# A change to a kernel

A Trainium2 kernel in Tile for eight cores. Each change is traced through the code before it is run; then its result is given, and at the end why.

## The reference

~~~python
import numpy as np
import jax
import jax.numpy as jnp
def _softmax(x, axis=-1):
    return jax.nn.softmax(x, axis=axis)
def _gelu(x):
    return jax.nn.gelu(x, approximate=True)
def _silu(x):
    return jax.nn.silu(x)
def _sigmoid(x):
    return jax.nn.sigmoid(x)
def _layernorm(x, axis=-1, eps=1e-05):
    m = jnp.mean(x, axis=axis, keepdims=True)
    v = jnp.var(x, axis=axis, keepdims=True)
    return (x - m) / jnp.sqrt(v + eps)
def _scatter_add(tgt, idx, src, axis=0):
    return tgt.at[idx].add(src)
def _segment_sum(src, seg, n):
    return jax.ops.segment_sum(src, seg, n)
kernel_name = 'mk_xattn_ffn_d1_seqx_r2_265ded'
def setup_float32(seed: int=0):
    np.random.seed(seed)
    _w = jnp.asarray
    def _rec_inputs():
        import jax
        import jax.numpy as jnp
        _rk = jax.random.key(0)
        x = -0.0003929 + 0.9999 * jax.random.normal(jax.random.fold_in(_rk, 1), (2, 2048, 512), jnp.float32)
        _lenS = 2048 - jax.random.randint(jax.random.fold_in(_rk, 7), (2,), 0, max(1, 2048 // 4) + 1, jnp.int32)
        _lenS2 = 77 - jax.random.randint(jax.random.fold_in(_rk, 8), (2,), 0, max(1, 77 // 4) + 1, jnp.int32)
        _ctx_768P = jax.random.normal(jax.random.fold_in(_rk, 11), (2, 16, 384), jnp.float32)
        _ctx_768c = jax.random.dirichlet(jax.random.fold_in(_rk, 511), 0.3 * jnp.ones((16,), jnp.float32), (2, 77))
        _ctx_768t = jnp.einsum('bsk,bkd->bsd', _ctx_768c, _ctx_768P)
        _ctx_768t = _ctx_768t * jax.lax.rsqrt(jnp.mean(jnp.square(_ctx_768t)) + 1e-12) * 0.953939
        ctx_768 = -0.00055796 + 0.999787 * (_ctx_768t + 0.3 * jax.random.normal(jax.random.fold_in(_rk, 611), (2, 77, 384), jnp.float32))
        return (x, ctx_768)
    x, ctx_768 = _rec_inputs()
    def _L0_xattn_setup():
        import jax, jax.numpy as jnp
        import numpy as np
        D = 512
        L = 384
        H = 16
        EPS = 1e-05
        def layer_norm(x, g, b):
            mu = jnp.mean(x, axis=-1, keepdims=True)
            var = jnp.var(x, axis=-1, keepdims=True)
            return (x - mu) * jax.lax.rsqrt(var + EPS) * g + b
        key = jax.random.key(0)
        ks = jax.random.split(key, 8)
        B, T, N = (4, 2048, 256)
        sq = lambda d: 1.0 / np.sqrt(d)
        return {'x': jax.random.normal(ks[0], (B, T, D), jnp.float32), 'xf': jax.random.normal(ks[1], (B, N, L), jnp.float32), 'norm_g': jnp.ones((D,), jnp.float32), 'norm_b': jnp.zeros((D,), jnp.float32), 'tnorm_g': jnp.ones((L,), jnp.float32), 'tnorm_b': jnp.zeros((L,), jnp.float32), 'Wq': jax.random.normal(ks[2], (D, D), jnp.float32) * sq(D), 'bq': jnp.zeros((D,), jnp.float32), 'Wk': jax.random.normal(ks[3], (L, D), jnp.float32) * sq(L), 'bk': jnp.zeros((D,), jnp.float32), 'Wv': jax.random.normal(ks[4], (L, D), jnp.float32) * sq(L), 'bv': jnp.zeros((D,), jnp.float32)}
    _L0_xattn_all = _L0_xattn_setup()
    _L0_xattn_in = {k: v for k, v in _L0_xattn_all.items() if k in ('norm_g', 'norm_b', 'tnorm_g', 'tnorm_b', 'Wq', 'bq', 'Wk', 'bk', 'Wv', 'bv')}
    del _L0_xattn_all
    def _L0_ffn_setup():
        import jax, jax.numpy as jnp
        import numpy as np
        D_MODEL, D_FF, RANK = (512, 2048, 128)
        B, S = (4, 2048)
        key = jax.random.key(0)
        ks = jax.random.split(key, 7)
        return {'x': jax.random.normal(ks[0], (B, S, D_MODEL), dtype=jnp.float32), 'U1': jax.random.normal(ks[1], (D_MODEL, RANK), dtype=jnp.float32) * 0.02, 'V1': jax.random.normal(ks[2], (RANK, D_FF), dtype=jnp.float32) * 0.02, 'b1': jnp.zeros((D_FF,), dtype=jnp.float32), 'U2': jax.random.normal(ks[3], (D_FF, RANK), dtype=jnp.float32) * 0.02, 'V2': jax.random.normal(ks[4], (RANK, D_MODEL), dtype=jnp.float32) * 0.02, 'b2': jnp.zeros((D_MODEL,), dtype=jnp.float32)}
    _L0_ffn_all = _L0_ffn_setup()
    _L0_ffn_in = {k: v for k, v in _L0_ffn_all.items() if k in ('U1', 'V1', 'b1', 'U2', 'V2', 'b2')}
    del _L0_ffn_all
    return {'x': x, 'ctx_768': ctx_768, 'L0_xattn_norm_g': _L0_xattn_in['norm_g'], 'L0_xattn_norm_b': _L0_xattn_in['norm_b'], 'L0_xattn_tnorm_g': _L0_xattn_in['tnorm_g'], 'L0_xattn_tnorm_b': _L0_xattn_in['tnorm_b'], 'L0_xattn_Wq': _L0_xattn_in['Wq'], 'L0_xattn_bq': _L0_xattn_in['bq'], 'L0_xattn_Wk': _L0_xattn_in['Wk'], 'L0_xattn_bk': _L0_xattn_in['bk'], 'L0_xattn_Wv': _L0_xattn_in['Wv'], 'L0_xattn_bv': _L0_xattn_in['bv'], 'L0_ffn_U1': _L0_ffn_in['U1'], 'L0_ffn_V1': _L0_ffn_in['V1'], 'L0_ffn_b1': _L0_ffn_in['b1'], 'L0_ffn_U2': _L0_ffn_in['U2'], 'L0_ffn_V2': _L0_ffn_in['V2'], 'L0_ffn_b2': _L0_ffn_in['b2']}
def reference_float32(x, ctx_768, L0_xattn_norm_g, L0_xattn_norm_b, L0_xattn_tnorm_g, L0_xattn_tnorm_b, L0_xattn_Wq, L0_xattn_bq, L0_xattn_Wk, L0_xattn_bk, L0_xattn_Wv, L0_xattn_bv, L0_ffn_U1, L0_ffn_V1, L0_ffn_b1, L0_ffn_U2, L0_ffn_V2, L0_ffn_b2):
    import jax
    import jax.numpy as jnp
    def _L0_xattn_ref(x, xf, norm_g, norm_b, tnorm_g, tnorm_b, Wq, bq, Wk, bk, Wv, bv):
        import jax, jax.numpy as jnp
        import numpy as np
        D = 512
        L = 384
        H = 16
        EPS = 1e-05
        def layer_norm(x, g, b):
            mu = jnp.mean(x, axis=-1, keepdims=True)
            var = jnp.var(x, axis=-1, keepdims=True)
            return (x - mu) * jax.lax.rsqrt(var + EPS) * g + b
        B, T, _ = x.shape
        N = xf.shape[1]
        hd = D // H
        xn = layer_norm(x, norm_g, norm_b)
        xfn = layer_norm(xf, tnorm_g, tnorm_b)
        q = (xn @ Wq + bq).reshape(B, T, H, hd)
        k = (xfn @ Wk + bk).reshape(B, N, H, hd)
        v = (xfn @ Wv + bv).reshape(B, N, H, hd)
        scores = jnp.einsum('bthd,bnhd->bhtn', q, k) / jnp.sqrt(jnp.float32(hd))
        w = jax.nn.softmax(scores, axis=-1)
        y = jnp.einsum('bhtn,bnhd->bthd', w, v).reshape(B, T, D)
        return y
    def _L0_ffn_ref(x, U1, V1, b1, U2, V2, b2):
        import jax, jax.numpy as jnp
        import numpy as np
        D_MODEL, D_FF, RANK = (512, 2048, 128)
        B, S = (4, 2048)
        P = jnp.einsum('bsd,dr->bsr', x, U1)
        H = jax.nn.gelu(jnp.einsum('bsr,rf->bsf', P, V1) + b1)
        Q = jnp.einsum('bsf,fr->bsr', H, U2)
        return jnp.einsum('bsr,rd->bsd', Q, V2) + b2
    x = x + _L0_xattn_ref(_layernorm(x, axis=-1), ctx_768, L0_xattn_norm_g, L0_xattn_norm_b, L0_xattn_tnorm_g, L0_xattn_tnorm_b, L0_xattn_Wq, L0_xattn_bq, L0_xattn_Wk, L0_xattn_bk, L0_xattn_Wv, L0_xattn_bv)
    x = x + _L0_ffn_ref(_layernorm(x, axis=-1), L0_ffn_U1, L0_ffn_V1, L0_ffn_b1, L0_ffn_U2, L0_ffn_V2, L0_ffn_b2)
    return x
_drawn_inputs = setup_float32
def setup_float32(seed=0):
    import zlib
    import numpy as np
    out = dict(_drawn_inputs(seed))
    spreads = {'L0_xattn_norm_g': (1.0, 0.2),
     'L0_xattn_norm_b': (0.0, 0.476),
     'L0_xattn_tnorm_g': (1.0, 0.2),
     'L0_xattn_tnorm_b': (0.0, 0.1),
     'L0_xattn_bq': (0.0, 0.476),
     'L0_xattn_bk': (0.0, 2.0),
     'L0_xattn_bv': (0.0, 0.1),
     'L0_ffn_b1': (0.0, 0.8),
     'L0_ffn_b2': (0.0, 0.8)}
    factors = {'L0_ffn_U1': 6.289, 'L0_ffn_V1': 6.251, 'L0_ffn_U2': 4.494, 'L0_ffn_V2': 4.735}
    for name, (base, spread) in spreads.items():
        noise = np.random.default_rng([zlib.crc32(name.encode()), seed]).standard_normal(out[name].shape)
        drawn = base * np.exp(spread * noise) if base else spread * noise
        out[name] = jnp.asarray(drawn.astype(out[name].dtype))
    for name, factor in factors.items():
        out[name] = (out[name] * factor).astype(out[name].dtype)
    return out
def setup_inputs():
    return {k: jnp.asarray(v).astype(jnp.bfloat16) for k, v in setup_float32(0).items()}
def reference(**inputs):
    out = reference_float32(**{k: v.astype(jnp.float32) for k, v in inputs.items()})
    return jax.tree.map(lambda v: v.astype(jnp.bfloat16), out)
~~~

## The kernel

This version passes the check below.

~~~python
import ml_dtypes
import numpy as np
import concourse.bass as bass
from concourse import mybir
from concourse.libnrt import PhysicalAddress, get_dma_mask_from_physical, logical_to_physical_core_id
BF = mybir.dt.bfloat16
F32 = mybir.dt.float32
AX = mybir.AxisListType
ALU = mybir.AluOpType
AF = mybir.ActivationFunctionType
ENG = mybir.EngineType
H, HD, N, D, L = 16, 32, 77, 512, 384
HN = H * N
NCH = 10
EPS = 1e-5
PAIRS = 2
TOK = 256
def input_shard_spec():
    return {"x": ("core_a", ("core_b", "hbm"), None), "ctx_768": ("core_a", None, None)}
def _route(arm):
    rank = arm.logical % 8
    root = logical_to_physical_core_id((arm.logical - rank) % 128, arm.node_id_4 & 1, trn_type="TRN2")
    return rank, PhysicalAddress.from_phys(root), get_dma_mask_from_physical(arm.pa.phys % 128, root)
def _arrivals(arm):
    me = arm.pa.phys % 128
    n = 0
    for r in range(1, 8):
        src = logical_to_physical_core_id((arm.logical + r) % 128, arm.node_id_4 & 1, trn_type="TRN2")
        n += bin(get_dma_mask_from_physical(src, me)).count("1")
    return n
def _chunk_heads(c):
    h0 = (128 * c) // N
    h1 = min((128 * c + 127) // N, H - 1)
    return h0, h1 - h0 + 1
def _consts():
    ident = np.eye(128, dtype=np.float32)
    vmask = np.zeros((128, 30), np.float32)
    sel = np.zeros((128, NCH * 128), np.float32)
    for c in range(NCH):
        h0, nh = _chunk_heads(c)
        for p in range(128):
            col = 128 * c + p
            if col < HN:
                vmask[p, 3 * c + col // N - h0] = 1.0
                sel[col // N, col] = -1.0
    rep = np.zeros((128, 3 * N), np.float32)
    for n in range(3 * N):
        rep[n % N, n] = 1.0
    early = np.concatenate([ident, vmask], axis=1)
    late = np.concatenate([sel, rep, np.ones((128, 1), np.float32)], axis=1)[0:N]
    return early.astype(ml_dtypes.bfloat16), late.astype(ml_dtypes.bfloat16)
GSPAN = [(0, 3), (2, 5), (4, 8), (7, 10)]
KW = 564
SEG = [(0, 6), (6, 12), (12, 16)]
def kernel(tc, ins, outs):
    nc = tc.nc
    out = outs[0]
    x = ins["x"]
    ctx = ins["ctx_768"]
    w = {k.replace("L0_xattn_", "").replace("L0_ffn_", "f_"): v for k, v in ins.items()}
    of = out.rearrange("b (c i p) d -> p (b c) i d", p=128, i=4)
    early, late = _consts()
    cst_d = nc.inline_tensor(early, name="kconsts")
    lat_d = nc.inline_tensor(late, name="kconsts2")
    with (
        tc.sbuf_pool(name="const", bufs=1) as cp,
        tc.sbuf_pool(name="work", bufs=2) as wp,
        tc.sbuf_pool(name="small", bufs=6) as sp,
        tc.psum_pool(name="pa", bufs=2) as pa_,
        tc.psum_pool(name="pd", bufs=2) as pd_,
        tc.psum_pool(name="py", bufs=4) as py,
    ):
        class Alternate:
            n = 0
            both = True
            def tile(self, shape, dt, tag, name="pt"):
                p = (pa_, pd_)[self.n % 2] if self.both else pa_
                self.n += 1
                return p.tile(shape, dt, tag=tag, name=name)
        pp = Alternate()
        x_sb = [cp.tile([128, D], BF, name=f"x{i}") for i in range(4)]
        vec1 = cp.tile([18, 128], BF, name="vec1")
        vec2 = cp.tile([16, 128], BF, name="vec2")
        where = {"norm_g": (vec1, 0), "norm_b": (vec1, 4), "tnorm_g": (vec1, 8), "tnorm_b": (vec1, 11), "bq": (vec1, 14), "f_b1": (vec2, 0)}
        def load_vec(eng, nm):
            v, r = where[nm]
            n = w[nm].shape[0] // 128
            eng.dma_start(out=v[r:r + n, :], in_=w[nm].rearrange("(a b) -> a b", b=128))
        ctx_sb = cp.tile([N, L], BF, name="ctx")
        cst = cp.tile([128, 158], BF, name="cst")
        ident = cst[:, 0:128]
        vmask = cst[:, 128:158]
        wk = cp.tile([128, 3, D], BF, name="wk")
        wq = cp.tile([128, 4, D], BF, name="wq")
        wv = cp.tile([128, 3, D], BF, name="wv")
        sel = cp.tile([128, NCH * 128], BF, name="sel")
        rep = cp.tile([N, 3 * N + 1], BF, name="rep")
        bk = cp.tile([1, D], BF, name="bk")
        bv = cp.tile([1, D], BF, name="bv")
        u1 = cp.tile([128, 4, 128], BF, name="u1")
        v1 = cp.tile([128, 2048], BF, name="v1")
        u2 = cp.tile([128, 16, 128], BF, name="u2")
        v2 = cp.tile([128, D], BF, name="v2")
        b2 = cp.tile([128, D], BF, name="b2")
        zero = cp.tile([128, D], BF, name="zero")
        mhalf = cp.tile([128, 3], F32, name="mhalf")
        ones = cp.tile([1, 128], BF, name="ones")
        kz = cp.tile([128, 4 * KW], BF, name="kz")
        xnT = [cp.tile([128, 4, TOK], BF, name=f"xnT{j}") for j in range(PAIRS)]
        xh = [cp.tile([128, D], BF, name=f"xh{i}") for i in range(4)]
        qTs = [cp.tile([128, 4, TOK], BF, name=f"qT{j}") for j in range(PAIRS)]
        ch = cp.tile([N, L], BF, name="ch")
        vblk = cp.tile([128, 30, HD + 1], BF, name="vblk")
        cT = cp.tile([128, 3, N], BF, name="cT")
        vs = cp.tile([N, D], BF, name="vs")
        vcol1 = cp.tile([128, 18], F32, name="vcol1")
        vcol2 = cp.tile([128, 16], F32, name="vcol2")
        x1 = [cp.tile([128, D], BF, name=f"x1_{i}") for i in range(4)]
        xb = [cp.tile([128, D], F32, name=f"xb{i}") for i in range(4)]
        mT = [cp.tile([128, TOK], BF, name=f"mT{j}") for j in range(PAIRS)]
        eT = [cp.tile([128, NCH, TOK], BF, name=f"eT{j}") for j in range(PAIRS)]
        b1z = cp.tile([128, 2048], BF, name="b1z")
        onesq = cp.tile([128, 128], BF, name="onesq")
        u1c = cp.tile([128, 4, 128], BF, name="u1c")
        mean = cp.tile([128, 128], BF, name="mean")
        x1T = [cp.tile([128, 4, 128], BF, name=f"x1T{i}") for i in range(4)]
        pr = [cp.tile([128, 128], BF, name=f"pr{i}") for i in range(4)]
        pT = [cp.tile([128, 128], BF, name=f"pT{i}") for i in range(4)]
        gT = [cp.tile([128, 16, 128], BF, name=f"g{i}") for i in range(4)]
        qF = [cp.tile([128, 128], BF, name=f"qF{i}") for i in range(4)]
        obuf = [cp.tile([128, D], BF, name=f"o{i}") for i in range(4)]
        recv = [cp.tile([128, 8, D], BF, name=f"recv{i}") for i in range(4)]
        def col(nm, k):
            v, r = where[nm]
            return (vcol1 if v is vec1 else vcol2)[:, r + k:r + k + 1]
        def loads():
            sy, ac, po = nc.sync, nc.scalar, nc.gpsimd
            def xl(eng, i):
                eng.dma_start(out=x_sb[i][:], in_=x[0, i * 128:(i + 1) * 128, :])
            xl(sy, 0)
            ac.dma_start(out=ctx_sb[:], in_=ctx[0])
            xl(sy, 1)
            ac.dma_start(out=cst[:], in_=cst_d[:, :])
            load_vec(sy, "norm_g")
            load_vec(sy, "norm_b")
            load_vec(ac, "tnorm_g")
            load_vec(ac, "tnorm_b")
            load_vec(po, "bq")
            po.dma_start(out=bk[:], in_=w["bk"].rearrange("(o d) -> o d", o=1))
            po.dma_start(out=wk[:], in_=w["Wk"].rearrange("(k p) d -> p k d", p=128))
            sy.dma_start(out=wq[:], in_=w["Wq"].rearrange("(k p) d -> p k d", p=128))
            xl(sy, 2)
            xl(sy, 3)
            load_vec(sy, "f_b1")
            sy.dma_start(out=wv[:], in_=w["Wv"].rearrange("(k p) d -> p k d", p=128))
            sy.dma_start(out=bv[:], in_=w["bv"].rearrange("(o d) -> o d", o=1))
            sy.dma_start(out=sel[0:H, :], in_=lat_d[0:H, 0:NCH * 128])
            sy.dma_start(out=rep[:], in_=lat_d[:, NCH * 128:NCH * 128 + 3 * N + 1])
            sy.dma_start(out=u1[:], in_=w["f_U1"].rearrange("(k p) r -> p k r", p=128))
            sy.dma_start(out=v1[:], in_=w["f_V1"][:, :])
            sy.dma_start(out=b2[:], in_=w["f_b2"][:].partition_broadcast(128))
            sy.dma_start(out=u2[:], in_=w["f_U2"].rearrange("(k p) r -> p k r", p=128))
            sy.dma_start(out=v2[:], in_=w["f_V2"][:, :])
        def setup():
            nc.vector.memset(zero[:], 0.0)
            nc.vector.memset(mhalf[:], -0.5)
            nc.vector.memset(ones[:], 1.0)
            nc.vector.memset(mean[:], -1.0 / D)
            nc.vector.memset(sel[:], 0.0)
            nc.vector.memset(kz[:], 0.0)
        def gelu_table():
            nc.scalar.activation(dummy[:], mhalf[:, 0:1], AF.Gelu_apprx_tanh)
        dummy = cp.tile([128, 1], F32, name="dummy")
        def setup2():
            nc.scalar.activation(dummy[:], mhalf[:, 0:1], AF.Exp)
            busy(10)
        def busy(n):
            wu = pp.tile([128, D], F32, tag="a", name="wu")
            for r in range(n):
                nc.tensor.matmul(wu[:], lhsT=zero[:, 0:128], rhs=zero[:], start=True, stop=True)
        def ln_stats(srcs, p, ab):
            n = len(srcs)
            st = sp.tile([128, 3, 6], F32, tag="st", name="st")
            mv = sp.tile([128, 3, 2], F32, tag="mv", name="mv")
            ve = sp.tile([128, 3], F32, tag="ve", name="ve")
            rs = sp.tile([128, 3], F32, tag="rs", name="rs")
            for i, src in enumerate(srcs):
                nc.vector.bn_stats(out=st[:p[i], i, :], in_=src)
            for i in range(n):
                nc.vector.bn_aggr(out=mv[:p[i], i, :], in_=st[:p[i], i, :])
            nc.vector.tensor_scalar(ve[:p[0], 0:n], mv[:p[0], 0:n, 1], ab[0], ab[1], op0=ALU.mult, op1=ALU.add)
            nc.gpsimd.tensor_tensor(rs[:p[0], 0:n], ve[:p[0], 0:n], mhalf[:p[0], 0:n], op=ALU.pow)
            return [(mv[:p[i], i, 0:1], rs[:p[i], i:i + 1]) for i in range(n)]
        def ln_apply(dst, src, mr, eng=None):
            mu, rs = mr
            (eng or nc.vector).tensor_scalar(dst, src, mu, rs, op0=ALU.subtract, op1=ALU.mult)
        XAB = (1.0 + EPS, EPS * EPS)
        def vectors1():
            vps = pp.tile([128, 1024], BF, tag="a")
            nc.tensor.transpose(vps[:, 0:18], vec1[:], ident[0:18, 0:18])
            nc.vector.tensor_copy(vcol1[:], vps[:, 0:18])
        def vectors2():
            vps = pp.tile([128, 1024], BF, tag="a")
            nc.tensor.transpose(vps[:, 0:16], vec2[:], ident[0:16, 0:16])
            nc.vector.tensor_copy(vcol2[:], vps[:, 0:16])
        def xT(j, act):
            for kk in range(2):
                ps = py.tile([128, 4, TOK], BF, tag="y", name="xps")
                for t in range(2):
                    for k in range(2):
                        nc.tensor.transpose(ps[:, k, t * 128:(t + 1) * 128], xh[2 * j + t][:, (2 * kk + k) * 128:(2 * kk + k + 1) * 128], ident)
                for k in range(2 * kk, 2 * kk + 2):
                    if kk in act:
                        nc.scalar.activation(xnT[j][:, k, :], ps[:, k % 2, :], AF.Identity, bias=col("norm_b", k), scale=col("norm_g", k))
                    else:
                        nc.vector.tensor_scalar(xnT[j][:, k, :], ps[:, k % 2, :], col("norm_g", k), col("norm_b", k), op0=ALU.mult, op1=ALU.add)
        def q_proj(j, g):
            ps = py.tile([128, TOK], F32, tag="y", name="qps")
            for k in range(4):
                nc.tensor.matmul(ps[:], lhsT=wq[:, k, g * 128:(g + 1) * 128], rhs=xnT[j][:, k, :], start=(k == 0), stop=(k == 3))
            nc.scalar.activation(qTs[j][:, g, :], ps[:], AF.Identity, bias=col("bq", g), scale=1.0)
        def ctx_T():
            cps = pp.tile([128, 8, 128], BF, tag="a")
            for k in range(3):
                nc.tensor.transpose(cps[:, k, 0:N], ch[:, k * 128:(k + 1) * 128], ident[0:N, 0:N])
            for k in range(3):
                nc.vector.tensor_scalar(cT[:, k, :], cps[:, k, 0:N], col("tnorm_g", k), col("tnorm_b", k), op0=ALU.mult, op1=ALU.add)
        def k_proj():
            kv = kz[:].rearrange("p (g c) -> p g c", c=KW)
            for gg in range(2):
                kps = py.tile([128, 4, 128], F32, tag="y", name="kps")
                for g in range(2):
                    nc.tensor.matmul(kps[:, g, 0:N], lhsT=bk[:, (2 * gg + g) * 128:(2 * gg + g + 1) * 128], rhs=ones[:, 0:N], start=(g == 0), stop=False, skip_group_check=True)
                for g in range(2):
                    for k in range(3):
                        nc.tensor.matmul(kps[:, g, 0:N], lhsT=wk[:, k, (2 * gg + g) * 128:(2 * gg + g + 1) * 128], rhs=cT[:, k, :], start=False, stop=(k == 2), skip_group_check=True)
                for h in range(4):
                    dst = kv[HD * h:HD * h + HD, 2 * gg:2 * gg + 2, N * h:N * h + N]
                    nc.scalar.copy(dst, kps[HD * h:HD * h + HD, 0:2, 0:N])
        def v_proj():
            vp = py.tile([128, D], F32, tag="y", name="vp")
            for k in range(3):
                nc.tensor.matmul(vp[0:N], lhsT=cT[:, k, :], rhs=wv[:, k, :], start=(k == 0), stop=False)
            nc.tensor.matmul(vp[0:N], lhsT=ones[:, 0:N], rhs=bv[:], start=False, stop=True)
            nc.scalar.copy(vs[:], vp[0:N])
        def v_blocks(half):
            ns = 15 - half
            rp = py.tile([128, D], F32, tag="y", name="rp")
            for q in range(5):
                c = 5 * half + q
                h0, _ = _chunk_heads(c)
                nh = min(3, H - h0)
                s = (128 * c) % N
                nc.tensor.matmul(rp[:, 96 * q:96 * q + 32 * nh], lhsT=rep[:, s:s + 128], rhs=vs[:, 32 * h0:32 * (h0 + nh)], start=True, stop=True)
            nc.vector.tensor_tensor(
                vblk[:, 15 * half:15 * half + ns, 0:HD], rp[:, 0:32 * ns].rearrange("p (h d) -> p h d", d=HD),
                vmask[:, 15 * half:15 * half + ns].unsqueeze(2).broadcast_to([128, ns, HD]), op=ALU.mult)
        last_exp = [None]
        mxs = {}
        def s_seg(j, t, q):
            a, b = SEG[q]
            if q == 0:
                mxs[j, t] = sp.tile([128, H], BF, tag="mx", name="mx")
            ps = pp.tile([128, 512], F32, tag="a")
            h = a
            while h < b:
                e = min(b, (h // 4 + 1) * 4)
                g = h // 4
                o = KW * g - 4 * N * g
                nc.tensor.matmul(ps[:, (h - a) * N:(e - a) * N], lhsT=qTs[j][:, g, t * 128:(t + 1) * 128], rhs=kz[:, o + h * N:o + e * N], start=True, stop=True)
                h = e
            nc.vector.reduce_max(out=mxs[j, t][:, a:b], in_=ps[:, 0:(b - a) * N].rearrange("p (h n) -> p h n", n=N), axis=AX.X)
        def max_T(j):
            mp = pp.tile([H, 1024], BF, tag="a")
            for t in range(2):
                nc.tensor.transpose(mp[:, t * 128:(t + 1) * 128], mxs[j, t][:], ident)
            nc.vector.tensor_copy(mT[j][0:H, :], mp[:, 0:TOK])
        def scores_exp(j, c0):
            ps = pp.tile([128, 2, TOK], F32, tag="a")
            for c in (c0, c0 + 1):
                o = ps[:, c - c0]
                first = True
                for g in range(4):
                    a, b = GSPAN[g]
                    if a <= c < b:
                        s = 512 * g + (c - 2 * g) * 128
                        nc.tensor.matmul(o, lhsT=kz[:, s:s + 128], rhs=qTs[j][:, g, :], start=first, stop=False)
                        first = False
                nc.tensor.matmul(o, lhsT=sel[:, c * 128:(c + 1) * 128], rhs=mT[j][:], start=False, stop=True)
            last_exp[0] = nc.scalar.activation(eT[j][:, c0:c0 + 2, :], ps[:], AF.Exp, scale=float(1.0 / np.sqrt(HD)))
        yps = {}
        def pv(i):
            j, t = i // 2, i % 2
            yp = yps[i] = [py.tile([128, 8, HD + 1], F32, tag="y", name=f"yp{hf}") for hf in range(2)]
            started = [False, False]
            for c in range(NCH):
                h0, nh = _chunk_heads(c)
                for hf in range(2):
                    a, b = max(h0, 8 * hf), min(h0 + nh, 8 * hf + 8)
                    if a >= b:
                        continue
                    last = (c == NCH - 1) if hf else (b == 8 and (128 * (c + 1) >= 8 * N))
                    nc.tensor.matmul(
                        yp[hf][:, a - 8 * hf:b - 8 * hf, :].rearrange("p h d -> p (h d)"),
                        lhsT=eT[j][:, c, t * 128:(t + 1) * 128],
                        rhs=vblk[:, 3 * c + a - h0:3 * c + b - h0, :].rearrange("p h d -> p (h d)"),
                        start=not started[hf], stop=last, skip_group_check=True)
                    started[hf] = True
        def recip(i):
            ri = sp.tile([128, H], F32, tag="ri", name="ri")
            for hf in range(2):
                nc.vector.reciprocal(out=ri[:, 8 * hf:8 * hf + 8].unsqueeze(2), in_=yps[i][hf][:, :, HD:HD + 1])
            return ri, wp.tile([128, H, HD], BF, tag="ys", name="ys")
        def scale(i, hf, ry):
            ri, ys = ry
            nc.vector.tensor_tensor(ys[:, 8 * hf:8 * hf + 8, :], yps[i][hf][:, :, 0:HD], ri[:, 8 * hf:8 * hf + 8].unsqueeze(2).broadcast_to([128, 8, HD]), op=ALU.mult)
        def resid(i, ry):
            (nc.gpsimd if i == 3 else nc.vector).tensor_tensor(x1[i][:], ry[1][:].rearrange("p h d -> p (h d)"), x_sb[i][:], op=ALU.add)
        def residual_bias(i):
            nc.gpsimd.tensor_tensor(xb[i][:], x1[i][:], b2[:], op=ALU.add)
        class Stats:
            def __init__(self, src):
                self.src = src
                self.st = sp.tile([128, 6], F32, tag="st1", name="st1")
                self.mv = sp.tile([128, 2], F32, tag="mv1", name="mv1")
                self.ve = sp.tile([128, 1], F32, tag="ve1", name="ve1")
                self.rs = sp.tile([128, 1], F32, tag="rs1", name="rs1")
            def bn(self):
                nc.vector.bn_stats(out=self.st[:], in_=self.src)
            def aggr(self):
                nc.vector.bn_aggr(out=self.mv[:], in_=self.st[:])
            def rstd(self):
                nc.vector.tensor_scalar(self.ve[:], self.mv[:, 1:2], 1.0, EPS, op0=ALU.mult, op1=ALU.add)
                nc.gpsimd.tensor_tensor(self.rs[:], self.ve[:], mhalf[:, 0:1], op=ALU.pow)
        hps = {}
        def center_u1():
            ps = pp.tile([128, 128], F32, tag="a", name="cps1")
            for k in range(4):
                nc.tensor.matmul(ps[:], lhsT=mean[:], rhs=u1[:, k, :], start=(k == 0), stop=(k == 3))
            nc.vector.tensor_tensor(u1c[:], u1[:], ps[:].unsqueeze(1).broadcast_to([128, 4, 128]), op=ALU.add)
        def x1_T(i, eng):
            ps = py.tile([128, 8, 128], BF, tag="y", name="hps")
            for k in range(4):
                nc.tensor.transpose(ps[:, k, :], x1[i][:, k * 128:(k + 1) * 128], ident)
            if eng is nc.scalar:
                nc.scalar.copy(x1T[i][:], ps[:, 0:4, :])
            else:
                nc.vector.tensor_copy(x1T[i][:], ps[:, 0:4, :])
        def p_mm(i, st):
            ps = py.tile([128, 128], F32, tag="y", name="pps")
            for k in range(4):
                nc.tensor.matmul(ps[:], lhsT=x1T[i][:, k, :], rhs=u1c[:, k, :], start=(k == 0), stop=(k == 3))
            nc.vector.tensor_scalar(pr[i][:], ps[:], st.rs[:], None, op0=ALU.mult)
        qps = {}
        def p_T(i):
            ps = py.tile([128, 1024], BF, tag="y", name="pTp")
            nc.tensor.transpose(ps[:, 0:128], pr[i][:], ident)
            nc.vector.tensor_copy(pT[i][:], ps[:, 0:128])
        hd = []
        def hidden_banks():
            pp.both = False
            for d in range(2):
                hd.append(pd_.tile([128, 4, 128], F32, tag="a", name=f"hd{d}"))
                nc.tensor.matmul(hd[d][:].rearrange("p a b -> p (a b)"), lhsT=zero[:, 0:128], rhs=zero[:], start=True, stop=True)
        def seed(q):
            nc.vector.tensor_copy(hd[q // 2][:], vcol2[:, 4 * q:4 * q + 4].unsqueeze(2).broadcast_to([128, 4, 128]))
        def v1_gelu(i, q, mode):
            hp = hd[q // 2] if mode == "D" else pp.tile([128, 4, 128], F32, tag="a", name="hp")
            for f in range(4 * q, 4 * q + 4):
                nc.tensor.matmul(hp[:, f % 4, :], lhsT=v1[:, f * 128:(f + 1) * 128], rhs=pT[i][:], start=(mode != "D"), stop=(mode != "T"), skip_group_check=(mode == "D"))
                if mode == "T":
                    nc.tensor.matmul(hp[:, f % 4, :], lhsT=b1z[:, f * 128:(f + 1) * 128], rhs=onesq[:], start=False, stop=True)
            if mode != "A":
                nc.scalar.activation(gT[i][:, 4 * q:4 * q + 4, :], hp[:], AF.Gelu_apprx_tanh)
            else:
                for f in range(4 * q, 4 * q + 4):
                    nc.scalar.activation(gT[i][:, f, :], hp[:, f % 4, :], AF.Gelu_apprx_tanh, bias=col("f_b1", f), scale=1.0)
        def u2_mm(i, q):
            if q == 0:
                qps[i] = py.tile([128, 128], F32, tag="y", name="qp")
            for f in range(4 * q, 4 * q + 4):
                nc.tensor.matmul(qps[i][:], lhsT=u2[:, f, :], rhs=gT[i][:, f, :], start=(f == 0), stop=(f == 15))
        def q_copy(i):
            nc.vector.tensor_copy(qF[i][:], qps[i][:])
        def v2_out(i):
            op = py.tile([128, D], F32, tag="y", name="op")
            nc.tensor.matmul(op[:], lhsT=qF[i][:], rhs=v2[:], start=True, stop=True)
            nc.vector.tensor_tensor(obuf[i][:], op[:], xb[i][:], op=ALU.add)
        with tc.collective(replica_groups=[list(range(8))], shared_outs=[r[:] for r in recv], sems=4) as cc:
            def send(i):
                for arm in tc.SwitchCoreId([ENG.Pool, ENG.SP], n=256):
                    rank, pa, mask = _route(arm)
                    if rank != 0:
                        cc.remote_dma(recv[i][:, rank, :], obuf[i][:], remote_sem=cc.sems[i], pid=pa.pnc, routing_id=pa.rid, dma_engine_mask=mask)
                    else:
                        if i == 0:
                            cc.wait_entry_barrier(synchronizes=[r[:] for r in recv])
                        cc.wait_inc(cc.sems[i], _arrivals(arm), acquire=[recv[i][:]])
                        nc.sync.dma_start(out=of[:, 0, i], in_=obuf[i][:])
                        nc.sync.dma_start(out=of[:, 1:8, i], in_=recv[i][:, 1:8])
            with tc.manual_schedule(engines={ENG.PE, ENG.Activation, ENG.DVE, ENG.Pool, ENG.SP}):
                setup()
                loads()
                setup2()
                n = ln_stats([x_sb[0][:], x_sb[1][:]], (128, 128), XAB)
                nk = ln_stats([ctx_sb[:]], (N,), (1.0, EPS))
                ln_apply(xh[0][:], x_sb[0][:], n[0])
                ln_apply(xh[1][:], x_sb[1][:], n[1])
                vectors1()
                ln_apply(ch[:], ctx_sb[:], nk[0])
                busy(2)
                xT(0, (0,))
                ctx_T()
                busy(3)
                q_proj(0, 0)
                q_proj(0, 1)
                n = ln_stats([x_sb[2][:], x_sb[3][:]], (128, 128), XAB)
                nc.gpsimd.tensor_copy(vblk[:, :, HD:HD + 1], vmask.unsqueeze(2))
                nc.gpsimd.memset(onesq[:], 1.0)
                nc.gpsimd.memset(b1z[:], 0.0)
                nc.gpsimd.dma_start(out=b1z[0:1, :], in_=w["f_b1"].rearrange("(o d) -> o d", o=1))
                for j in range(PAIRS):
                    nc.gpsimd.memset(mT[j][:], 0.0)
                k_proj()
                q_proj(0, 2)
                ln_apply(xh[2][:], x_sb[2][:], n[0])
                ln_apply(xh[3][:], x_sb[3][:], n[1])
                s_seg(0, 0, 0)
                q_proj(0, 3)
                xT(1, (0, 1))
                s_seg(0, 0, 1)
                s_seg(0, 0, 2)
                s_seg(0, 1, 0)
                s_seg(0, 1, 1)
                v_proj()
                s_seg(0, 1, 2)
                q_proj(1, 0)
                max_T(0)
                q_proj(1, 1)
                scores_exp(0, 0)
                q_proj(1, 2)
                v_blocks(0)
                v_blocks(1)
                q_proj(1, 3)
                center_u1()
                scores_exp(0, 2)
                s_seg(1, 0, 0)
                scores_exp(0, 4)
                s_seg(1, 0, 1)
                s_seg(1, 0, 2)
                scores_exp(0, 6)
                s_seg(1, 1, 0)
                s_seg(1, 1, 1)
                scores_exp(0, 8)
                s_seg(1, 1, 2)
                pv(0)
                pv(1)
                max_T(1)
                ra = recip(0)
                scale(0, 0, ra)
                scale(0, 1, ra)
                scores_exp(1, 0)
                rb = recip(1)
                resid(0, ra)
                sa = Stats(x1[0][:])
                scale(1, 0, rb)
                sa.bn()
                scale(1, 1, rb)
                sa.aggr()
                resid(1, rb)
                sa.rstd()
                scores_exp(1, 2)
                scores_exp(1, 4)
                x1_T(0, nc.scalar)
                sb = Stats(x1[1][:])
                sb.bn()
                scores_exp(1, 6)
                p_mm(0, sa)
                vectors2()
                sb.aggr()
                sb.rstd()
                scores_exp(1, 8)
                x1_T(1, nc.vector)
                gelu_table()
                p_T(0)
                F = (("D", "A", "T", "A"), ("T", "A", "D", "A"), ("D", "A", "D", "A"), ("D", "A", "D", "T"))
                hidden_banks()
                seed(0)
                p_mm(1, sb)
                pv(2)
                v1_gelu(0, 0, F[0][0])
                pv(3)
                v1_gelu(0, 1, F[0][1])
                residual_bias(0)
                residual_bias(1)
                rc = recip(2)
                scale(2, 0, rc)
                scale(2, 1, rc)
                resid(2, rc)
                p_T(1)
                rd = recip(3)
                scale(3, 0, rd)
                scale(3, 1, rd)
                resid(3, rd)
                sc = Stats(x1[2][:])
                sc.bn()
                sc.aggr()
                sc.rstd()
                sd = Stats(x1[3][:])
                seq = [(i, q) for i in range(4) for q in range(4)]
                for n, (i, q) in enumerate(seq):
                    if n + 2 < 16:
                        i2, q2 = seq[n + 2]
                        v1_gelu(i2, q2, F[i2][q2])
                    if n == 4:
                        seed(0)
                        v2_out(0)
                        send(0)
                    if n == 5:
                        p_T(2)
                        sd.bn()
                        sd.aggr()
                        sd.rstd()
                        residual_bias(2)
                        residual_bias(3)
                        seed(2)
                        x1_T(3, nc.vector)
                    if n == 7:
                        p_mm(3, sd)
                    u2_mm(i, q)
                    if q == 3:
                        q_copy(i)
                    if n == 3:
                        p_mm(2, sc)
                    if n == 7:
                        p_T(3)
                        seed(0)
                    if q == 0 and i > 1:
                        v2_out(i - 1)
                        send(i - 1)
                    if n == 0:
                        x1_T(2, nc.vector)
                        seed(2)
                    if n == 9:
                        seed(2)
                v2_out(3)
                send(3)
~~~

## The check

Each version is built for the chip and then run in the instruction-level simulator with its race detector on. The run must end, and the outputs must be finite and agree with the reference within bounds. A version can fail by a data race, a semaphore race, a deadlock, NaN or inf, wrong values, a read of memory that it has not written, or a refusal by the build. The simulator fills memory that was never written with NaN and refuses most reads of bytes that still belong to an earlier tile. Tile gives a tile its slot at its first write; tiles of one tag take their slots in the order in which the code first writes them, while other ready work may be reordered; a deadlock over slots is found when the kernel is built.

## Change 1, to the kernel above

~~~diff
--- before.py
+++ after.py
@@ -508,33 +508,39 @@
                 sc.rstd()
                 sd = Stats(x1[3][:])
                 seq = [(i, q) for i in range(4) for q in range(4)]
-                for n, (i, q) in enumerate(seq):
+                def v1_next(n):
                     if n + 2 < 16:
                         i2, q2 = seq[n + 2]
                         v1_gelu(i2, q2, F[i2][q2])
+                for n, (i, q) in enumerate(seq):
+                    if n not in (8, 9):
+                        v1_next(n)
                     if n == 4:
                         seed(0)
                         v2_out(0)
                         send(0)
                     if n == 5:
                         p_T(2)
+                        seed(2)
                         sd.bn()
+                        x1_T(3, nc.vector)
                         sd.aggr()
                         sd.rstd()
                         residual_bias(2)
                         residual_bias(3)
-                        seed(2)
-                        x1_T(3, nc.vector)
+                    if n == 6:
+                        seed(0)
                     if n == 7:
+                        v1_next(8)
                         p_mm(3, sd)
                     u2_mm(i, q)
                     if q == 3:
                         q_copy(i)
                     if n == 3:
                         p_mm(2, sc)
-                    if n == 7:
+                    if n == 8:
+                        v1_next(9)
                         p_T(3)
-                        seed(0)
                     if q == 0 and i > 1:
                         v2_out(i - 1)
                         send(i - 1)
~~~

### Trace

1. Hunk contents, in order.
 - The loop's head becomes `def v1_next(n)`, called at the top "if n not in (8, 9)". It touches `hd`, the `pa_` tag "a" and `gT`.
 - At n == 5, `seed(2)` and `x1_T(3, nc.vector)` move up among the statistics of `sd` (hd[1], one `py` tile, x1T[3]).
 - At n == 6 there is a new `seed(0)` (hd[0]).
 - At n == 7, `v1_next(8)` precedes `p_mm(3, sd)`.
 - After `u2_mm` at n == 8 come `v1_next(9)` and `p_T(3)`. The `seed(0)` that stood at n == 7 is gone.

2. Does every quarter still run exactly once? `v1_gelu` takes index n+2 with index = 4i+q, and 0 and 1 run before the loop.
 - n=0 gives 2, n=1 gives 3, and so on to n=6 giving 8.
 - n=7 gives 9 at the top, then `v1_next(8)` gives 10. n=8 gives 11 through `v1_next(9)`, and n=9 gives none.
 - n=10 gives 12 and n=13 gives 15. For n=14 and 15 the test `n + 2 < 16` is false.
 Indices 2 to 15 appear once each, in ascending order.

3. Is each `gT` quarter written before `u2_mm` reads it? Index 10 is issued at n=7 and read at n=10. Index 11 is issued at n=8, after `u2_mm(2,0)`, and read at n=11. Index 9 is issued at n=7 and read at n=9. Every other index keeps its distance of two trips, so no read precedes its writer.

4. Does each "D" quarter find its own seed? By F, the D indices are 0, 8, 12 on hd[0] and 6, 10, 14 on hd[1].
 - hd[0]: `seed(0)` before the loop, index 0; `seed(0)` at n=4, index 8 at the top of n=6; `seed(0)` at n=6, which stands after that top call; index 12 at n=10.
 - hd[1]: `seed(2)` at n=0, index 6 at the top of n=4; `seed(2)` at n=5, index 10 at n=7; `seed(2)` at n=9, index 14 at n=12.
 Seeds and uses alternate strictly on both banks. The removed `seed(0)` of n=7 is replaced by the one at n=6, so no bias is doubled or lost.

5. Could the earlier `seed(0)` overwrite hd[0] while index 8's Gelu still reads it, or collide in the bank? The write is `nc.vector.tensor_copy(hd[q // 2][:], ...)` and the read is `nc.scalar.activation(..., hp[:], ...)` on the same tile. Tile tracks that write-after-read and serialises same-bank accesses of two engines, so DVE waits for the Gelu. The same holds for `seed(2)` at n=5 behind index 6's Gelu from n=4.

6. Does accumulation onto a DVE seed still work? The Trainium skill's PSUM page says VectorE writes leave the written-bits alone, and a matmul without the first flag adds where the bit is set. `hidden_banks` sets all 512 columns with a full `start=True` matmul. D matmuls use `start=(mode != "D")`, which is False, and the A and T quarters write `pa_` tiles in other banks. Nothing clears the bits.

7. Operands of the moved FFN steps. `p_T(2)` still precedes index 8. `p_T(3)` at n=8 reads pr[3], written by `p_mm(3, sd)` at n=7, and pT[3] is first needed by index 12 at n=10. `x1_T(3)` reads x1[3], written by `resid(3, rd)` before the loop, and needs no statistic. `sd.rstd()` at n=5 precedes `p_mm(3, sd)`, and bn still precedes aggr.

8. Do the `py` slots close a cycle? New order around the change: op0, qp1 (n=4), pTp2, hps3 (n=5), pps3 (n=7), qp2, pTp3, op1 (n=8).
 - Before qp2, pps3's reader (`tensor_scalar` into pr[3]) and qp1's reader `q_copy(1)` are both written at n=7.
 - pTp2 and hps3 have their DVE copies at n=5.
 With four slots, only qp2 stays open past n=8, until `q_copy(2)` at n=11. Each reused slot's last reader stands earlier in the code. On `pa_`, index 9 and index 11 take tiles whose earlier Gelus are already issued, and index 10 takes none.

9. Can the in-order engines block each other? DVE's `seed(0)` at n=6 waits for ACT index 8, which waits for PE's matmuls, which wait for pT[2] and the n=4 seed, all earlier on DVE. PE's index 10 at n=7 waits for `seed(2)` of n=5, which waits for index 6. PE's `p_T(3)` waits for pr[3], earlier on DVE, and comes after index 11 in PE order. Every edge points back in the code.

10. Names: `v1_next` closes over `seq` and `F`, both assigned before the first call, and its parameter n shadows the loop's n. `send` calls keep their places and order.

11. Weighing: no fault found. The riskiest new access is `seed(0)` at n=6 into hd[0]; the top call `v1_next(n)` of the same trip, printed before it, closes it. The forecast is a pass.

Verdict before the run: it passes the check (chance of passing: 96 in 100).

### Result

The version passed the check.

## Why change 1 passed

A near version gave wrong values:

~~~text
AssertionError: relative error 2.469237e-01 > 2e-2
assert 0.24692367483161576 < 0.02
~~~

From that version to this one:

~~~diff
--- before.py
+++ after.py
@@ -529,4 +529,5 @@
                         residual_bias(2)
                         residual_bias(3)
+                    if n == 6:
                         seed(0)
                     if n == 7:
~~~

The place most easily broken is hd[0], used by D quarters 8 and 12. A D quarter's matmuls run with `start=(mode != "D")`, which is False. By the Trainium skill's PSUM page, TensorE then adds onto whatever lies there, since the bits set by `hidden_banks` stay set and a VectorE write does not change them. Each D quarter therefore needs at least one `seed` of its bank after the previous D quarter has been read and before its own matmuls; a second one only writes the same bias again.

Index 8 is `v1_gelu(2, 0, "D")`, called at the top of n == 6. The line `if n == 6:` puts `seed(0)` after that call, and before index 12 at n == 10.

The near version lacks that line, so `seed(0)` runs at the end of the n == 5 block. It only rewrites the bias that n == 4 had already put there. Index 8 then uses it, and nothing reseeds hd[0] before index 12. Index 12's four hidden chunks for token tile 3 are added to index 8's bias plus product for tile 2, and Gelu takes the sum. All values are initialised and all accesses ordered, so the only symptom is "relative error 2.469237e-01 > 2e-2". The two versions differ in nothing else. The rule comes from the code and the PSUM page.

The trace in hindsight. The forecast was right. Step 4 decided it: it lists `seed(0)` at n=6 "after that top call", between index 8 and index 12, and the near version fails exactly when that position is lost. Recounted, D indices 0, 8, 12 use hd[0] and 6, 10, 14 use hd[1], each with its own seed; indices 2 to 15 each run once. The pass settles, in the check, the slot and queue-order doubts of steps 8 and 9; the chip itself is not run.

To carry over. When a reseed of a PSUM bank is moved in a software-pipelined loop whose matmuls accumulate without the first flag, list seeds and uses per bank in issue order and check that they alternate; a seed placed so early that it comes before the bank's previous use is silently redundant and leaves the next use unseeded.
